# A change to a kernel

A Trainium2 kernel in raw Bass for eight cores. Each change is traced through the code before it is run; then its result is given, and at the end why.

## The inputs

The reference program's inputs, by name, type and shape, before any split over the cores:

~~~text
L0_attn_x: float32 [8, 512, 128]
L0_attn_w_qkv: float32 [384, 128]
L0_attn_w_proj: float32 [128, 128]
L0_attn_b_proj: float32 [128]
L0_ffn_Wr: float32 [128, 8]
L0_ffn_br: float32 [8]
L0_ffn_W1: float32 [8, 128, 128]
L0_ffn_b1: float32 [8, 128]
L0_ffn_W2: float32 [8, 128, 128]
L0_ffn_b2: float32 [8, 128]
L1_attn_Wq: float32 [128, 128]
L1_attn_bq: float32 [128]
L1_attn_Wk: float32 [128, 128]
L1_attn_bk: float32 [128]
L1_attn_Wv: float32 [128, 128]
L1_attn_bv: float32 [128]
L1_attn_Wo: float32 [128, 128]
L1_attn_bo: float32 [128]
L1_ffn_w_gate: float32 [352, 128]
L1_ffn_w_up: float32 [352, 128]
L1_ffn_w_down: float32 [128, 352]
~~~

## The kernel

This version passes the check below. Parts that the changes do not touch are left out, as marked.

~~~python
from contextlib import ExitStack
import concourse.bass as bass
from concourse import mybir
CORES = 8
P = 128
T, D = 512, 128
NT = T // P
H, DH = 16, 8
HG = 4
G = H // HG
E = 8
CAP = CORES * T // E
I = 352
IP = 384
IC = IP // P
BLOCK = 16
U = H * NT
LAG = 26
PVLAG = 2
LAST_LAG, LAST_PVLAG = 16, 8
HALF = T // 2
PAIR = 2
S_RING, RING = 2, 3
P_RING = 4
ROWS = 64
# ... lines 26 to 35 left out
EPS = 1e-5
# ... lines 37 to 42 left out
OWN, LAST = 0, CORES
UNITS = range(CORES + 1)
START = [n * U for n in range(CORES)] + [(CORES + 3) * U]
ATTENTION = [(at + 16 * g, (kind, g)) for g in range(G) for at, kind in ((15, "negsplit"), (19, "neg"))]
# ... lines 47 to 52 stand in the diff
    (56, "o"), (58, "osum"), (60, "oscale"))] + [(84, ("open",)), (88, ("oback",)), (90, ("proj",)), (90, ("again",)), (91, ("rest",))]
# ... lines 54 to 57 left out
PREPARE_BESIDE = [
    (-74, ("load",)), (-60, ("stats", 0)), (-58, ("ln", 0)), (-44, ("xT", 0)), (-40, ("q", 0)), (-36, ("q", 1)),
# ... lines 60 to 67 stand in the diff
                (144, ("equal",)), (146, ("rank",)), (148, ("argmax",)), (150, ("tally",))]
EXPERTS = [(138, ("gate",)), (140, ("xg",)), (144, ("maskT",)), (144, ("xgT",))]
# ... lines 70 to 82 stand in the diff
    (92, ("xmax", 0)), (93, ("fqx", 0)), (94, ("fmx", 0)), (95, ("xmax", 1)), (96, ("fqx", 1)), (97, ("fmx", 1)),
    (110, ("xqT", 0)), (111, ("silu", 0)), (111, ("up", 0)), (112, ("silu", 1)), (112, ("up", 1)), (113, ("xqT", 1)),
    (114, ("hid", 0)), (115, ("hid", 1)),
    (116, ("hmax", 0)), (117, ("silu", 2)), (117, ("up", 2)), (118, ("hscale", 0)), (119, ("silu", 3)),
    (119, ("up", 3)), (120, ("hrec", 0)), (121, ("hid", 2)), (122, ("hlow", 0)), (123, ("fqh", 0)), (124, ("hid", 3)),
    (125, ("hmax", 1)), (126, ("hmagic", 0)), (127, ("fmh", 0)), (128, ("hscale", 1)), (129, ("hrec", 1)),
# ... lines 89 to 103 stand in the diff
           (130, ("warm", 5, "hrec1")), (131, ("warm", 5, "hv1")), (133, ("warm", 5, "hm1"))],
}
def halved(kind, unit):
    return OWN < unit < LAST if kind in ("q", "k", "v") else kind == "proj" and unit < LAST - 1
# ... lines 108 to 113 left out
def pieces_of(unit):
    if unit == OWN + 1:
        return sorted([(-START[unit] - 32, ("load",))] + ATTENTION + PROJECT_BESIDE + PREPARE_BESIDE[1:]
                      + ROUTE_BESIDE, key=lambda s: s[0])
# ... lines 118 to 124 stand in the diff
SCHEDULE = sorted(((START[unit] + at, piece, unit) for unit in UNITS for at, piece in pieces_of(unit)),
                  key=lambda s: s[0])
STEPS = range(SCHEDULE[0][0], SCHEDULE[-1][0] + 1)
# ... lines 128 to 134 stand in the diff
    for unit in UNITS:
# ... lines 136 to 139 left out
    for unit in UNITS:
# ... lines 141 to 150 left out
    for unit in UNITS:
# ... lines 152 to 162 left out
    of, turn, wide = {}, 0, 0
    for step in STEPS:
        at = turned_at(step)
# ... lines 166 to 169 left out
        for piece, unit in AT_STEP[step]:
# ... lines 171 to 181 left out
BANK = banks()
SOURCE = {("h", 0, 0): ("xgT",), ("y", 0, 0): ("h", E - 1, 1), ("silu", 0): ("xqT", 0), ("silu", 2): ("xqT", 1), ("down", 0): ("hqT", 1),
          ("down", 1): ("hqT", NT - 1), ("logits",): ("xT", 2)}
# ... lines 185 to 190 left out
def layer_of(unit):
    return int(unit == LAST)
# ... lines 193 to 195 left out
        at = summed_at(step - 2 * half)
# ... lines 197 to 203 left out
def vector_reads_at(step):
    def late(at, piece, unit):
        if piece[0] not in ("proj", "logits") or tile_at(at, 0) is None:
            return 0
        return 4 if piece[0] == "logits" and logits_turned(unit) else 2
    return [(step - n, piece, unit) for n in (4, 2, 0) for piece, unit in AT_STEP.get(step - n, [])
# ... lines 210 to 216 stand in the diff
    return OWN < unit < LAST - 1
def ordinals():
    n, of = {}, {}
# ... lines 220 to 222 left out
    for step in STEPS:
# ... lines 224 to 229 left out
        for unit, block, cols in columns_at(step):
            if cols.stop == T:
                event("block", unit, block)
        for piece, unit in AT_STEP[step]:
# ... lines 234 to 242 left out
def upto(kind, *at):
    return ORDINAL[(kind,) + at] + 1
def times(piece, unit):
    return ORDINAL[("piece", piece), unit] + 1
def fills(piece, unit):
    return ORDINAL[("fill", BANK[piece, unit]), piece, unit] + 1
def two_layers(nc, x, wq0, wk0, wv0, wp0, bp0, wr, br, w1, b1, w2, b2,
               wq1, bq1, wk1, bk1, wv1, bv1, wo1, bo1, wg, wu, wd, earlier, out):
    with ExitStack() as ctx:
        def sb(name, shape, dt=F32):
            return ctx.enter_context(nc.sbuf_tensor(name, shape, dt))
        def sem(name):
            return ctx.enter_context(nc.semaphore(name))
        ident = sb("ident", [P, P])
        identb = sb("identb", [P, P], BF16)
        upto_here = sb("upto_here", [P, P], BF16)
        before = sb("before", [P, P], BF16)
        onesb = sb("onesb", [P, P], BF16)
        iota8 = sb("iota8", [P, NT, E], I32)
        power = sb("power", [P, NT])
# ... lines 263 to 265 left out
        wqk_in = [[sb(f"w{n}{l}_in", [P, P]) for n in "qk"] for l in range(2)]
        wqk = [[sb(f"w{n}{l}", [P, P]) for n in "qk"] for l in range(2)]
        wv = [sb(f"wv{l}", [P, P]) for l in range(2)]
        wo = [sb(f"wo{l}", [P, P]) for l in range(2)]
        bo = [sb(f"bo{l}", [P, P]) for l in range(2)]
        bqk1 = sb("bqk1", [P, 2])
        bq1s = sb("bq1s", [P, 1])
# ... lines 273 to 276 left out
        br_sb = sb("br_sb", [P, E])
        earlier_sb = sb("earlier_sb", [P, CORES])
# ... lines 279 to 284 left out
        wamax, wscale, wrec = (sb(f"w{n}", [P, 3, IP // BLOCK]) for n in ("amax", "scale", "rec"))
# ... lines 286 to 298 left out
        oT = sb("oT", [P, T])
        qk_f = sb("qk_f", [P, 2, T])
        qk_rest = sb("qk_rest", [P, 2, T])
        parts = sb("parts", [P, 2 * 3, T], BF16)
        x0 = x2 = sb("x_before", [P, NT, D])
        x1 = x3 = sb("x_after", [P, NT, D])
# ... lines 305 to 310 stand in the diff
        rstd = sb("rstd", [P, 4, NT])
        xc = xq = sb("xc", [P, NT, D])
        xg = sb("xg", [P, NT, D])
        xgT = sb("xgT", [P, T])
        xn = sb("xn", [P, NT, D])
        xT = sb("xT", [P, T])
        xT_routed = sb("xT_routed", [P, T])
        logitT = sb("logitT", [P, P])
        logit_wide = sb("logit_wide", [P, NT, SQUARE])
        logit = logit_wide[:, :, 0:E]
        behind = sb("behind", [P, NT, E])
        top = sb("top", [P, NT])
        equal = sb("equal", [P, NT, E])
        rank = sb("rank", [P, NT, E])
        first = sb("first", [P, NT])
        mask = sb("mask", [P, NT, E])
        own_mask = sb("own_mask", [P, NT, E])
        own_maskb = sb("own_maskb", [P, NT, E], BF16)
        tally = sb("tally", [P, NT, E])
        tallyb = sb("tallyb", [P, NT, E], BF16)
# ... lines 331 to 335 left out
        taken = sb("taken", [P, NT])
# ... lines 337 to 342 left out
        silu2, hm, y_out, hq = (free[:, at:at + n * w].rearrange("p (n w) -> p n w", n=n)
                                for at, n, w in ((0, NT, I), (NT * I, NT, I), (2 * NT * I, NT, D),
# ... lines 345 to 354 stand in the diff
        half_square = sb("half_square", [P, NT])
# ... lines 356 to 358 left out
        raw, wval, wmagic = (sb(name, [P, 3, IP])[:] for name in ("raw", "wval", "wmagic"))
        wgrid = wval
# ... lines 361 to 364 left out
        ps_side = [bank(f"ps_ring{n}")[:] for n in range(RING)]
# ... lines 366 to 371 left out
        qkv_weights_in = sem("qkv_weights_in")
        raw_in = sem("raw_in")
        bo_in = sem("bo_in")
        weights_in = [sem(f"weights_in{n}") for n in range(2)]
# ... lines 376 to 379 left out
        w_ready = sem("w_ready")
# ... lines 381 to 389 left out
        stats_ready = sem("stats_ready")
# ... lines 391 to 398 left out
        copied = [sem(f"copied{n}") for n in range(BANKS)]
        var_ready = sem("var_ready")
        rstd_ready = [sem(f"rstd_ready{n}") for n in range(4)]
        xn_ready = [sem(f"xn_ready{n}") for n in range(4)]
        parts_ready = [sem(f"parts_ready_{n}") for n in "qk"]
        qk_rows = [[sem(f"qk_rows{s}{g}") for g in range(G)] for s in range(2)]
        placed = [sem(f"placed{l}") for l in range(2)]
        xb_ready = sem("xb_ready")
        shifted_ready = sem("shifted_ready")
        expl_ready = sem("expl_ready")
        mask_ready = sem("mask_ready")
# ... lines 410 to 416 stand in the diff
        xrec_ready = sem("xrec_ready")
# ... lines 418 to 430 left out
        SCALE = (float(DH) ** -0.5, float(D) ** -0.5)
        N_FIRST, N_CONSTS = 3, 6
        raw_loads = [(n, c, w[P * c:min(P * (c + 1), I), :]) for n, w in ((0, wg), (1, wu)) for c in range(IC)]
        qkv_loads = [(wqk_in[0][0], wq0), (wqk_in[0][1], wk0), (wv[0], wv0)]
        loads = [[(dst[:], src) for dst, src in of] for of in (
            ((wo[0], wp0), (wr_sb, wr), (br_sb, br.partition_broadcast(P)), (earlier_sb, earlier.partition_broadcast(P)),
             (w1_sb, w1), (w2_sb, w2), (b1_sb, b1)),
            ((wqk_in[1][0], wk1), (wqk_in[1][1], wq1), (wv[1], wv1), (wo[1], wo1),
             (bo[1], bo1.partition_broadcast(P)), (bv1_sb, bv1.partition_broadcast(P))))]
# ... lines 440 to 446 left out
        def by_group(w, g):
            return w.rearrange("k (d g b a) -> k g a d b", g=G, b=2, a=2)[:, g]
# ... lines 449 to 456 left out
        def bcast(m, n):
            return m.unsqueeze(len(m.shape)).to_broadcast(list(m.shape) + [n])
        def blocks(m, d):
            return m.rearrange("p t (b k) -> p t b k", k=BLOCK)
        def wait_copied(engine, piece, unit):
            engine.wait_ge(copied[BANK[piece, unit]], fills(piece, unit))
# ... lines 463 to 465 left out
        def wait_filled(engine, piece, unit):
            engine.wait_ge(filled[BANK[piece, unit]], fills(piece, unit))
# ... lines 468 to 487 left out
        def split_in_three(engine, op, part, src, rest, done, first=True):
# ... lines 489 to 503 left out
        def elementwise(engine, op, step, piece, unit):
# ... lines 505 to 508 left out
            if kind == "ln":
                n = piece[1]
                if op is nc.vector:
                    engine.wait_ge(rstd_ready[n], times(piece, unit))
                    for t in range(NT):
                        last = op.tensor_scalar(xn[:, t, :], norm_of(n, unit)[:, t, :], moments[:, n, t, 0:1],
# ... lines 515 to 520 stand in the diff
                last.then_inc(xn_ready[n], 1)
            if kind in ("qsplit", "ksplit"):
# ... lines 523 to 536 left out
            if kind == "xb":
                if unit == 0:
                    engine.wait_ge(bo_in, 16)
                if unit == LAST:
                    engine.wait_ge(weights_in[1], 16 * len(loads[1]))
# ... lines 542 to 547 stand in the diff
            if kind == "xg":
                engine.wait_ge(gate_ready, 1)
                op.tensor_tensor(xg[:], xn[:], bcast(gate[:], D), ALU.mult).then_inc(xg_ready, 1)
# ... lines 551 to 644 left out
        def _(pool):
# ... lines 646 to 682 left out
            for step in STEPS:
                for piece, unit in AT_STEP[step]:
# ... lines 685 to 694 left out
                    if kind == "negsplit":
# ... lines 696 to 701 left out
                        neg = negmax[:, unit % 2, first:last].rearrange("p (h t a) -> p a h t", a=2, t=NT)
                        split_in_three(pool, gp, lambda n: negparts_by_part[:, n, :, hs], neg, negrest[:, :, hs],
                                       negparts_ready)
                    if kind == "place":
# ... lines 706 to 719 stand in the diff
                        gp.tensor_scalar(var_eps[:, 3, :], sumsq[:], 1.0 / D, EPS, ALU.mult, ALU.add)
                        pool.drain()
                        gp.tensor_tensor(rstd[:, 3, :], var_eps[:, 3, :], power[:], ALU.pow)
                        pool.drain()
# ... lines 724 to 728 left out
                        gp.memset(hq[:, :, I:IP], 0.0).then_inc(hq_padded, 1)
                    if kind == "wval":
                        pool.wait_ge(w_scaled, 1)
# ... lines 732 to 744 stand in the diff
                        elementwise(pool, gp, step, piece, unit)
# ... lines 746 to 748 left out
        def _(act):
# ... lines 750 to 755 left out
            for step in STEPS:
# ... lines 757 to 765 left out
                for piece, unit in AT_STEP[step]:
# ... lines 767 to 770 left out
                    if kind == "neg":
# ... lines 772 to 774 left out
                        sc.activation(negT[sent, :], ps[sent, 0:P // 2].bitcast(BF16), ACT.Copy)\
                          .then_inc(ps_copied, 1)
                    if kind == "xqT":
                        tokens = slice(HALF * piece[1], HALF * (piece[1] + 1))
# ... lines 779 to 790 stand in the diff
                          .then_inc(copied[bank], 1)
                    if kind in ("xT", "xgT"):
                        dst = xgT if kind == "xgT" else xT_routed if piece == ("xT", 2) else xT
                        wait_filled(act, piece, unit)
                        sc.activation(dst[:], ps[:], ACT.Copy).then_inc(ps_copied, 1)
# ... lines 796 to 812 stand in the diff
                        wait_filled(act, piece, unit)
                        sc.activation(vx[unit % 2][:, tiles_of(piece), :, 0:DH],
                                      ps[:].rearrange("p (t h j) -> p t h j", t=NT, j=DH)[:, tiles_of(piece)],
                                      ACT.Copy).then_inc(ps_copied, 1)
# ... lines 817 to 851 left out
        def _(pe):
            te = nc.tensor
            pe.wait_ge(consts_ready, N_FIRST)
            def wait_side_free(step, piece, unit):
                wait_bank_free(pe, piece, unit)
# ... lines 857 to 863 stand in the diff
                for t in tiles:
                    last = te.transpose(ps[:, P * t:P * (t + 1)], src(t), ident[:])
                last.then_inc(ps_filled, 1)
# ... lines 867 to 869 left out
            def event(name, unit):
# ... lines 871 to 881 stand in the diff
                    "hamax0": (hamax_ready, 1), "hamax1": (hamax_ready, 2),
                    "hrec0": (hrec_ready, 1), "hrec1": (hrec_ready, 2), "hv1": (hv_ready, 2), "hm1": (hm_ready, 2),
                }[name]
            for step in STEPS:
# ... lines 886 to 941 left out
                        last.then_inc(block_done, 1)
# ... lines 943 to 949 stand in the diff
                            wait_copied(pe, ("turned", U - 1), unit if step > START[unit] else unit - 1)
                        pe.wait_ge(*event(piece[2], unit))
                        keep_warm(piece[1])
                    if kind == "neg":
                        pe.wait_ge(negparts_ready, 3 * upto("neg", unit, piece[1]))
# ... lines 955 to 971 stand in the diff
                        for t in range(NT):
                            last = te.matmul(ps[:, P * t:P * (t + 1)], oT[:, P * t:P * (t + 1)], wo[1][:],
                                             start=False, stop=(t == NT - 1))
                        last.then_inc(ps_filled, 1)
                    elif kind == "proj":
                        if unit == 0:
                            pe.wait_ge(weights_in[0], 16 * len(loads[0]))
                        pe.wait_ge(oT_ready, unit + 1)
                        for t in range(NT)[tiles_of(piece)]:
                            last = te.matmul(ps[:, P * t:P * (t + 1)], oT[:, P * t:P * (t + 1)], wo[layer][:],
# ... lines 982 to 988 stand in the diff
                            pe.wait_ge(placed[layer], 1)
                        te.matmul(ps[:, tokens_of(piece)], wqk[layer]["qk".index(kind)][:], xT[:, tokens_of(piece)],
                                  start=True, stop=True)\
                          .then_inc(ps_filled, 1)
# ... lines 993 to 1000 left out
                    if kind == "logits" and logits_turned(unit):
# ... lines 1002 to 1004 left out
                        last.then_inc(ps_filled, 1)
                    elif kind == "logits":
                        for t in range(NT):
                            last = te.matmul(ps[:, E * t:E * (t + 1)], xT_routed[:, P * t:P * (t + 1)], wr_sb[:],
# ... lines 1009 to 1022 stand in the diff
                        pe.wait_ge(consts_ready, N_CONSTS)
                        for t in range(NT):
                            last = te.transpose(ps[0:E, P * t:P * (t + 1)], own_mask[:, t, :], ident[:])
                        last.then_inc(ps_filled, 1)
# ... lines 1027 to 1057 left out
                    if kind == "down":
# ... lines 1059 to 1062 left out
                                                 start=(c == 0), stop=(c == IC - 1))
# ... lines 1064 to 1070 stand in the diff
                                                ident[0:rows, 0:rows])
                        last.then_inc(ps_filled, 1)
        @block.vector
        def _(dve):
# ... lines 1075 to 1096 left out
            for step in STEPS:
# ... lines 1098 to 1103 left out
                for at, piece, unit in vector_reads_at(step):
# ... lines 1105 to 1136 left out
                    if kind == "oscale":
# ... lines 1138 to 1140 left out
                        ve.tensor_tensor(o_sb[:, :, values].rearrange("p b (n d) -> p b n d", n=WITH),
                                         pv_turned[:, :, 0:WITH * DH].rearrange("p b (n d) -> p b n d", n=WITH),
                                         bcast(rsum[:], DH), ALU.mult).then_inc(o_scaled, 1)
# ... lines 1144 to 1150 stand in the diff
                        ts = tiles_of(piece)
                        ve.tensor_tensor(after[:, ts, :], ps[:].rearrange("p (t d) -> p t d", t=NT)[:, ts, :],
                                         xb[slot][:, ts, :], ALU.add)\
                          .then_inc(ps_copied, 1)
# ... lines 1155 to 1159 left out
                    if kind == "logits":
                        if unit == OWN:
                            dve.wait_ge(weights_in[0], 16 * len(loads[0]))
                        if logits_turned(unit):
# ... lines 1164 to 1169 stand in the diff
                                             br_sb[:].unsqueeze(1).to_broadcast([P, NT, E]), ALU.add)\
                              .then_inc(ps_copied, 1)
# ... lines 1172 to 1192 left out
                    if kind == "tally":
                        dve.wait_ge(where_ready, unit + 1)
                        chosen = bcast(first[:], E)
                        if unit == OWN:
                            ve.tensor_tensor(own_mask[:], behind[:], chosen, ALU.is_equal)
                            ve.tensor_tensor(own_maskb[:], behind[:], chosen, ALU.is_equal).then_inc(mask_ready, 1)
# ... lines 1199 to 1209 stand in the diff
                        dve.drain()
                        ve.reciprocal(gate[:], esum[:]).then_inc(gate_ready, 1)
                    if kind == "count":
                        wait_filled(dve, piece, unit)
                        ve.scalar_tensor_tensor(out=keep[:], in0=ps[:, 0:NT * E].rearrange("p (t e) -> p t e", t=NT),
                                                scalar=float(CAP), in1=own_mask[:], op0=ALU.is_lt, op1=ALU.mult)\
# ... lines 1216 to 1226 stand in the diff
                        ps, ps_copied = ps_side[BANK[("y", t, a), unit]], copied[BANK[("y", t, a), unit]]
                        if a == 0:
                            ve.tensor_scalar(routed[:, t, :], ps[:, 0:D], gate[:, t:t + 1], None, ALU.mult)\
                              .then_inc(ps_copied, 1)
                        else:
                            dve.drain()
                            ve.scalar_tensor_tensor(out=routed[:, t, :], in0=ps[:, 0:D], scalar=gate[:, t:t + 1],
# ... lines 1234 to 1251 stand in the diff
                        wait_filled(dve, ("proj",), unit)
# ... lines 1253 to 1342 left out
    for core in range(CORES):
# ... lines 1344 to 1353 left out
~~~

## The check

Each version is built for the chip and then run in the instruction-level simulator with its race detector on. The run must end, and the outputs must be finite and agree with the reference within bounds. A version can fail by a data race, a semaphore race, a deadlock, NaN or inf, wrong values, a read of memory that it has not written, or a refusal by the build. The simulator fills memory that was never written with NaN and refuses most reads of bytes that still belong to an earlier tile. The race detector takes semaphore waits and drains, with what follows from them, as order. Queue order serves between TensorE's matmuls and transposes, except in the row-tile case below; on another engine it does not order a compute instruction's write after an earlier compute instruction's read, whatever the distance. It also counts as data races, when nothing orders them, two engines on one PSUM bank and 32-partition quadrant, reads included; two matmuls from different row tiles of one tiling mode into one bank and quadrant; and two Pool instructions in which different Q7 cores both read or both write the same 16 partitions, the cores being counted from each operand's start partition. A wait on an engine's compute instruction covers its earlier compute instructions. Most reads of SBUF or PSUM bytes last written under another tensor's name are refused, padding included.

## Change 1, to the kernel above

~~~diff
--- before.py
+++ after.py
@@ -47,6 +47,8 @@
 ATTENTION += [(at + 16 * (WITH * f + WITH - 1), (kind, f)) for f in range(G // WITH) for at, kind in (
     (44, "o"), (46, "osum"), (48, "oscale"))] + [(98, ("oback",))]
 PROJECT = [(100, ("proj",))]
+PROJECT_LAST = [(94, ("open",)), (100, ("proj",)), (101, ("projT",)), (101, ("square",)), (102, ("deviation",)),
+                (103, ("copyT",))]
 PROJECT_BESIDE = [(104, ("proj", 0)), (108, ("proj", 1))]
 ATTENTION_LAST = [(at + 8 * q, (kind, q)) for q in range(H // PAIR) for at, kind in ((7, "negsplit"), (11, "neg"))]
 ATTENTION_LAST += [(at + 26 * f, (kind, f)) for f in range(G // WITH) for at, kind in (
@@ -60,8 +62,7 @@
     (-32, ("qsplit",)), (-32, ("k", 0)), (-28, ("k", 1)), (-24, ("ksplit",)), (-14, ("xb",)), (-8, ("v", 0)),
     (-4, ("v", 1)), (-11, ("rows", 0)), (-5, ("rows", 1)), (7, ("rows", 2)), (21, ("rows", 3)),
 ]
-ROUTE = [(102, ("stats", 2)), (104, ("ln", 2)), (113, ("xT", 2)), (117, ("logits",)), (119, ("top",)),
-         (121, ("equal",)), (123, ("rank",)), (125, ("argmax",)), (127, ("tally",))]
+ROUTE = [(117, ("logits",)), (119, ("top",)), (121, ("equal",)), (123, ("rank",)), (125, ("argmax",)), (127, ("tally",))]
 ROUTE_OWN = [(112, ("stats", 2)), (114, ("ln", 2)), (128, ("xT", 2)), (132, ("logits",)), (135, ("top",)),
              (137, ("equal",)), (139, ("rank",)), (141, ("argmax",)), (143, ("tally",))]
 ROUTE_BESIDE = [(112, ("stats", 2)), (114, ("ln", 2)), (128, ("xT", 2)), (136, ("logits",)), (141, ("top",)),
@@ -70,13 +71,16 @@
 HSTEP = ([2 * U + at for at in (48, 52)] + [n * U + at for n in (3, 4) for at in (4, 12, 16, 48, 52)]
          + [5 * U + at for at in (4, 12, 16, 48)])
 EXPERTS += [(at, ("h", n // 2, n % 2)) for n, at in enumerate(HSTEP)]
-YSTEP = {(t, a): (5 * U + 52, 6 * U + 12, 6 * U + 48, 6 * U + 52)[2 * t + a] if t < 2 else (LAST - 1) * U + 101
+YSTEP = {(t, a): (5 * U + 52, 6 * U + 12, 6 * U + 48, 6 * U + 52)[2 * t + a] if t < 2 else (LAST - 1) * U + (69, 75, 80, 85)[2 * t + a - 4]
          for t in range(NT) for a in range(2)}
 EXPERTS += [(at, ("y", *n)) for n, at in YSTEP.items()]
-EXPERTS += [(at + (13 if n[0] > 1 else 3), ("gated", *n)) for n, at in YSTEP.items()]
+EXPERTS += [(at + 3, ("gated", *n)) for n, at in YSTEP.items()] + [(60, ("centre", 0))]
+BOTH = START[LAST - 1] - START[LAST]
 PREPARE_LAST = [
-    (-60, ("count",)), (-59, ("x2",)), (-43, ("stats", 1)), (-42, ("ln", 1)), (-38, ("xT", 1)), (-36, ("k",)),
-    (-35, ("q",)), (-34, ("qsplit",)), (-34, ("ksplit",)), (-31, ("v",)), (-30, ("xb",)), (-32, ("xbc",)),
+    (BOTH + 88, ("full",)), (BOTH + 88, ("stats", 1)), (BOTH + 89, ("ln", 1)), (BOTH + 90, ("forms",)),
+    (-60, ("count",)), (-59, ("choose",)), (-38, ("xT", 1)), (-36, ("k",)), (-35, ("q",)),
+    (-34, ("remain", 1)), (-34, ("remain", 0)), (-34, ("middle", 1)), (-34, ("low", 1)), (-34, ("middle", 0)),
+    (-34, ("low", 0)), (-31, ("v",)), (-30, ("x2",)), (-30, ("xb",)), (-29, ("xbc",)),
 ] + [(-33, ("rows", g)) for g in range(G)] + [(-46, ("zeros",))]
 GATED = [
     (92, ("square",)), (93, ("factors",)),
@@ -89,15 +93,15 @@
     (130, ("hlow", 1)), (131, ("fqh", 1)), (132, ("hmagic", 1)), (133, ("fmh", 1)), (134, ("hqT", 0)),
     (135, ("hqT", 1)), (137, ("hqT", 2)), (138, ("hqT", 3)), (139, ("down", 0)), (140, ("down", 1)),
 ]
-WEIGHTS = [(82, ("centre",)), (65, ("wscale",)), (67, ("wval",)), (78, ("wmagic",)), (80, ("wround",)), (103, ("wT", 0)), (118, ("wT", 1)),
-           (122, ("wT", 2))]
+WEIGHTS = [(82, ("centre", 1)), (65, ("wscale",)), (67, ("wval",)), (78, ("wmagic",))]
+WEIGHTS += [(START[LAST] - START[LAST - 1] + at + 8 * n, (kind, n)) for kind, at in (("wround", 8), ("wT", 17))
+            for n in range(3)]
 LATER = [(22, ("loads", 0)), (38, ("loads", 1)), (U + 6, ("biases", 0)), (2 * U + 6, ("biases", 1)),
          (3 * U + 6, ("biases", 2)), (4 * U + 6, ("biases", 3)), (5 * U + 6, ("raw",)), (5 * U + 40, ("place",))]
 WARM = {
     OWN: [(-57, ("warm", 12, "consts")), (-23, ("warm", 16, "v"))],
-    LAST - 1: [(99, ("warm", 5, "turned")), (112, ("warm", 4, "rstd2")), (114, ("warm", 3, "xn2")),
-               (118, ("warm", 5, "logits"))],
-    LAST: [(-59, ("warm", 7, "count")), (-43, ("warm", 5, "stats1")), (-39, ("warm", 4, "rstd1")),
+    LAST - 1: [(118, ("warm", 5, "logits"))],
+    LAST: [(-59, ("warm", 4, "count")),
            (-32, ("warm", 8, "first_q")), (-29, ("warm", 6, "first_v")),
            (94, ("warm", 5, "xrec0")), (95, ("warm", 7, "xm0")),
            (120, ("warm", 5, "hamax0")), (123, ("warm", 5, "hrec0")), (125, ("warm", 5, "hamax1")),
@@ -118,7 +122,7 @@
     beside = [(-50 - 2 * int(s[1][0] == "stats"), s[1]) if unit == OWN + 3 and s[1] in (("stats", 0), ("ln", 0)) else s
               for s in PREPARE_BESIDE]
     return ((ATTENTION_LAST if unit == LAST else ATTENTION)
-            + ([] if unit == LAST else PROJECT_BESIDE if halved("proj", unit) else PROJECT)
+            + ([] if unit == LAST else PROJECT_BESIDE if halved("proj", unit) else PROJECT_LAST if unit == LAST - 1 else PROJECT)
             + (PREPARE_LAST + GATED if unit == LAST else PREPARE if unit == OWN else beside)
             + ([] if unit == LAST else ROUTE_OWN if unit == OWN else ROUTE if unit == LAST - 1 else ROUTE_BESIDE)
             + (EXPERTS + LATER if unit == OWN else []) + (WEIGHTS if unit == LAST - 1 else []) + WARM.get(unit, []))
@@ -128,7 +132,7 @@
 AT_STEP = {step: [] for step in STEPS}
 for _at, _piece, _unit in SCHEDULE:
     AT_STEP[_at].append((_piece, _unit))
-FILLING = ("neg", "proj", "again", "rest", "xT", "q", "k", "v", "logits", "count", "maskT", "xgT", "h", "y", "xqT",
+FILLING = ("neg", "proj", "projT", "again", "rest", "xT", "q", "k", "v", "logits", "count", "maskT", "xgT", "h", "y", "xqT",
            "silu", "up", "hqT", "down", "wT")
 BANKS = RING + S_RING * PAIR
 def tile_at(step, lag):
@@ -210,7 +214,7 @@
             if late(step - n, piece, unit) == n]
 def vector_does(step, piece, unit):
     return (tile_at(step, 0) is None and (step > 0 or unit == OWN)
-            and (piece, unit) not in ((("xb",), OWN), (("ksplit",), LAST), (("fqh", 0), LAST), (("fmh", 0), LAST)))
+            and (piece, unit) not in ((("xb",), OWN), (("fqh", 0), LAST), (("fmh", 0), LAST)))
 def scalar_rounds(step, unit):
     return tile_at(step, 0) is None and (step > 0 or unit == OWN)
 def logits_turned(unit):
@@ -305,6 +309,7 @@
         x1_own = sb("x_after_own", [P, NT, D])
         routed = sb("routed", [P, NT, D])
         xb = [sb(f"xb{s}", [P, NT, D]) for s in range(2)]
+        squares = sb("squares", [P, T])
         stats = sb("stats", [P, NT, 6])
         moments = sb("moments", [P, 4, NT, 2])
         var_eps = sb("var_eps", [P, 4, NT])
@@ -345,10 +350,12 @@
                                                  (2 * NT * I + T, NT, IP)))
         hid, hqT = (hidden[:, at:at + n * w].rearrange("p (n w) -> p n w", n=n)
                     for at, n, w in ((0, NT, I), (NT * I, NT, IP)))
-        wo_c = sb("wo_c", [P, P])
-        bo_c = sb("bo_c", [P, P])
+        wo_c = [sb(f"wo_c{l}", [P, P]) for l in range(2)]
+        bo_c = [sb(f"bo_c{l}", [P, P]) for l in range(2)]
         means_in = sb("means_in", [P, 2, 6])
         means = sb("means", [P, 2, 2])
+        own_norm = sb("own_norm", [P, 2, NT])
+        mean_of = sb("mean_of", [P, 2, NT])
         xbc = sb("xbc", [P, NT, D])
         sumsq = sb("sumsq", [P, NT])
         half_rstd = sb("half_rstd", [P, NT])
@@ -410,7 +417,9 @@
         tally_ready = sem("tally_ready")
         gate_ready = sem("gate_ready")
         xg_ready = sem("xg_ready")
-        centred = sem("centred")
+        centred = [sem(f"centred{l}") for l in range(2)]
+        form_chosen = sem("form_chosen")
+        x2_ready = sem("x2_ready")
         xbc_ready = sem("xbc_ready")
         half_rstd_ready = sem("half_rstd_ready")
         factors_ready = sem("factors_ready")
@@ -515,6 +524,9 @@
                                                 rstd[:, n, t:t + 1], ALU.subtract, ALU.mult)
                 else:
                     engine.drain()
+                    if n == 2 and unit == OWN:
+                        for m, of in enumerate((moments[:, 2, :, 0], rstd[:, 2, :])):
+                            op.tensor_scalar(own_norm[:, m, :], of, 1.0, 0.0, ALU.mult, ALU.add)
                     op.tensor_tensor(xc[:], norm_of(n, unit)[:], bcast(moments[:, n, :, 0], D), ALU.subtract)
                     engine.drain()
                     last = op.tensor_tensor(xn[:], xc[:], bcast(rstd[:, n, :], D), ALU.mult)
@@ -542,6 +554,13 @@
                 if unit >= 2:
                     wait_all_copied(engine, "proj", unit - 2)
                 layer = layer_of(unit)
+                if unit == LAST - 1:
+                    engine.wait_ge(centred[0], 3)
+                    op.tensor_tensor(xb[unit % 2][:], x0[:], bcast(moments[:, 0, :, 0], D), ALU.subtract)
+                    engine.drain()
+                    op.tensor_tensor(xb[unit % 2][:], xb[unit % 2][:],
+                                     bo_c[0][:].unsqueeze(1).to_broadcast([P, NT, D]), ALU.add).then_inc(xb_ready, 1)
+                    return
                 op.tensor_tensor(xb[unit % 2][:], norm_of(layer, unit)[:],
                                  bo[layer][:].unsqueeze(1).to_broadcast([P, NT, D]), ALU.add)\
                   .then_inc(xb_ready, 1)
@@ -706,14 +725,26 @@
                         pool.wait_ge(weights_in[1], 16 * len(loads[1]))
                         for j in range(2):
                             for g in range(G):
-                                last = gp.tensor_copy(wqk[1][j][:, 32 * g:32 * (g + 1)], by_group(wqk_in[1][j], g))
+                                last = gp.tensor_scalar(wqk[1][j][:, 32 * g:32 * (g + 1)], by_group(wqk_in[1][j], g),
+                                                        (SCALE[1], 1.0)[j], 0.0, ALU.mult, ALU.add)
                         last.then_inc(placed[1], 1)
+                    if kind == "deviation":
+                        wait_copied(pool, ("proj",), unit)
+                        gp.tensor_scalar(var_eps[:, 2, :], sumsq[:], 1.0 / D, EPS, ALU.mult, ALU.add)
+                        pool.drain()
+                        gp.tensor_tensor(rstd[:, 2, :], var_eps[:, 2, :], power[:], ALU.pow).then_inc(rstd_ready[2], 1)
                     if kind == "xbc":
-                        pool.wait_ge(centred, 3)
-                        pool.wait_ge(var_ready, upto("var", LAST, 1))
-                        gp.tensor_tensor(xbc[:], x2[:], bcast(moments[:, 1, :, 0], D), ALU.subtract)
+                        pool.wait_ge(x2_ready, 1)
+                        pool.wait_ge(centred[1], 3)
+                        gp.tensor_tensor(mean_of[:, 0, :], moments[:, 1, :, 0], own_norm[:, 0, :], ALU.subtract)
                         pool.drain()
-                        gp.tensor_tensor(xbc[:], xbc[:], bo_c[:].unsqueeze(1).to_broadcast([P, NT, D]), ALU.add)\
+                        gp.tensor_tensor(mean_of[:, 1, :], mean_of[:, 0, :], taken[:], ALU.mult)
+                        pool.drain()
+                        gp.tensor_tensor(mean_of[:, 0, :], mean_of[:, 1, :], own_norm[:, 0, :], ALU.add)
+                        pool.drain()
+                        gp.tensor_tensor(xbc[:], x2[:], bcast(mean_of[:, 0, :], D), ALU.subtract)
+                        pool.drain()
+                        gp.tensor_tensor(xbc[:], xbc[:], bo_c[1][:].unsqueeze(1).to_broadcast([P, NT, D]), ALU.add)\
                           .then_inc(xbc_ready, 1)
                     if kind == "factors":
                         wait_copied(pool, ("again",), unit)
@@ -732,13 +763,14 @@
                         gp.tensor_tensor(blocks(wval, IP), blocks(raw, IP), bcast(wrec[:], BLOCK), ALU.mult)\
                           .then_inc(w_valued, 1)
                     if kind == "wround":
+                        of = slice(piece[1], piece[1] + 1)
                         pool.wait_ge(w_magic, 1)
-                        gp.tensor_tensor(wval, wval, wmagic, ALU.add)
+                        gp.tensor_tensor(wval[:, of], wval[:, of], wmagic[:, of], ALU.add)
                         pool.drain()
-                        gp.tensor_tensor(wval, wval, wmagic, ALU.subtract)
+                        gp.tensor_tensor(wval[:, of], wval[:, of], wmagic[:, of], ALU.subtract)
                         pool.drain()
-                        gp.tensor_tensor(blocks(wgrid, IP), blocks(wval, IP), bcast(wscale[:], BLOCK), ALU.mult)\
-                          .then_inc(w_ready, 1)
+                        gp.tensor_tensor(blocks(wgrid[:, of], IP), blocks(wval[:, of], IP), bcast(wscale[:, of], BLOCK),
+                                         ALU.mult).then_inc(w_ready, 1)
                     if (piece, unit) == (("xb",), OWN):
                         pool.wait_ge(xn_ready[0], 1)
                     if not vector_does(step, piece, unit):
@@ -779,12 +811,14 @@
                         wait_filled(act, piece, unit)
                         sc.activation(xT[:, tokens], ps[:, tokens], ACT.Copy).then_inc(ps_copied, 1)
                     if kind == "square":
-                        bank = BANK[("again",), unit]
-                        wait_filled(act, ("again",), unit)
+                        of = ("again",) if unit == LAST else ("proj",)
+                        bank = BANK[of, unit]
+                        wait_filled(act, of, unit)
                         for t in range(NT):
-                            last = sc.activation(xg[:, t, :], ps_side[bank][:, P * t:P * (t + 1)], ACT.Square,
-                                                 accum_out=sumsq[:, t:t + 1])
+                            last = sc.activation(squares[:, P * t:P * (t + 1)], ps_side[bank][:, P * t:P * (t + 1)],
+                                                 ACT.Square, accum_out=sumsq[:, t:t + 1])
                         last.then_inc(copied[bank], 1)
+                    if kind == "square" and unit == LAST:
                         wait_filled(act, ("rest",), unit)
                         bank = BANK[("rest",), unit]
                         sc.activation(x3[:].rearrange("p t d -> p (t d)"), ps_side[bank][:], ACT.Copy)\
@@ -796,17 +830,21 @@
                     if kind in ("q", "k"):
                         layer, j = layer_of(unit), "qk".index(kind)
                         wait_filled(act, piece, unit)
-                        scale = SCALE[layer] if j == 0 else 1.0
+                        scale = SCALE[0] if j == layer == 0 else 1.0
                         if layer == 1 and j == 0:
                             act.wait_ge(bias_scaled, 1)
                         bias = 0.0 if layer == 0 else bq1s[:] if j == 0 else bqk1[:, 1:2]
                         if scalar_rounds(step, unit):
                             sc.activation(parts[:, 3 * j, :], ps[:], ACT.Identity, bias=bias, scale=scale)\
                               .then_inc(parts_ready[j], 1)
-                        if unit != OWN:
+                        if OWN < unit < LAST:
                             tokens = tokens_of(piece)
                             sc.activation(qk_f[:, j, tokens], ps[:, tokens], ACT.Identity, bias=bias, scale=scale)\
                               .then_inc(ps_copied, 1)
+                    if kind == "middle":
+                        j = piece[1]
+                        wait_copied(act, ("qk"[j],), unit)
+                        sc.activation(parts[:, 3 * j + 1, :], qk_rest[:, j, :], ACT.Copy).then_inc(parts_ready[j], 1)
                     if kind == "v" and unit != LAST:
                         if unit < 2:
                             act.wait_ge(rows_fixed, unit + 1)
@@ -857,7 +895,8 @@
                 if BANK[piece, unit] >= RING and unit > OWN:
                     done = upto("pair", unit if unit == LAST and step > START[LAST] else LAST - 1, U // PAIR - 1)
                     pe.wait_ge(max_done, done)
-                source = ("xT", layer_of(unit)) if piece[0] in ("q", "k", "v") else SOURCE.get(piece)
+                source = (("xT", layer_of(unit)) if piece[0] in ("q", "k", "v") else
+                          ("projT",) if (piece, unit) == (("logits",), LAST - 1) else SOURCE.get(piece))
                 if source and BANK[source, unit] != BANK[piece, unit]:
                     wait_copied(pe, source, unit)
             def turn(ps, ps_filled, src, tiles=range(NT)):
@@ -871,11 +910,9 @@
                 return {
                     "consts": (consts_ready, N_FIRST),
                     "turned": (pv_read, upto("o", unit, G // WITH - 1)),
-                    "v": (qkv_weights_in, 16 * len(qkv_loads)), "xn2": (xn_ready[2], LAST),
-                    "rstd1": (rstd_ready[1], 1), "rstd2": (rstd_ready[2], LAST),
+                    "v": (qkv_weights_in, 16 * len(qkv_loads)),
                     "first_q": (parts_ready[0], 3 * LAST + 1),
                     "first_v": (copied[BANK[("v",), LAST]], fills(("v",), LAST)),
-                    "stats1": (stats_ready, upto("var", LAST, 1)),
                     "logits": (copied[BANK[("logits",), LAST - 1]], fills(("logits",), LAST - 1)),
                     "count": (copied[BANK[("count",), LAST]], fills(("count",), LAST)),
                     "xrec0": (xrec_ready, 1), "xm0": (xm_ready, 1),
@@ -943,7 +980,8 @@
                 for piece, unit in AT_STEP[step]:
                     kind, side, layer = piece[0], BANK.get((piece, unit), 0), layer_of(unit)
                     ps, ps_filled = ps_side[side], filled[side]
-                    if kind in FILLING and (piece, unit) not in ((("proj",), LAST), (("again",), LAST)):
+                    if kind in FILLING and (piece, unit) not in ((("proj",), LAST), (("again",), LAST), (("proj",), LAST - 1),
+                                                                   (("projT",), LAST - 1)):
                         wait_side_free(step, piece, unit)
                     if kind == "warm":
                         if unit > OWN:
@@ -955,17 +993,27 @@
                         te.transpose(ps[:, 0:P // 2].bitcast(BF16),
                                      negparts[:], identb[:]).then_inc(ps_filled, 1)
                     if kind == "open":
-                        pe.wait_ge(xbc_ready, 1)
-                        for of in (("proj",), ("again",)):
+                        pe.wait_ge(*((xbc_ready, 1) if unit == LAST else (xb_ready, unit + 1)))
+                        if unit == LAST - 1:
+                            wait_side_free(step, ("proj",), unit)
+                            te.matmul(ps_side[BANK[("proj",), unit]][:], ident[:],
+                                      xb[unit % 2][:].rearrange("p t d -> p (t d)"), start=True, stop=False)
+                            wait_side_free(step, ("projT",), unit)
+                            for t in range(NT):
+                                te.matmul(ps_side[BANK[("projT",), unit]][:, P * t:P * (t + 1)],
+                                          xb[unit % 2][:, t, :], ident[:], start=(t == 0), stop=False)
+                        for of in (("proj",), ("again",)) if unit == LAST else ():
                             wait_side_free(step, of, unit)
                             te.matmul(ps_side[BANK[of, unit]][:], ident[:], xbc[:].rearrange("p t d -> p (t d)"),
                                       start=True, stop=False)
-                    if kind in ("proj", "again") and unit == LAST:
+                    if kind in ("proj", "again") and unit >= LAST - 1:
                         pe.wait_ge(oT_ready, unit + 1)
                         for t in range(NT):
-                            last = te.matmul(ps[:, P * t:P * (t + 1)], oT[:, P * t:P * (t + 1)], wo_c[:],
+                            last = te.matmul(ps[:, P * t:P * (t + 1)], oT[:, P * t:P * (t + 1)], wo_c[layer][:],
                                              start=False, stop=(t == NT - 1))
                         last.then_inc(ps_filled, 1)
+                    elif kind == "projT":
+                        te.matmul(ps[:], wo_c[layer][:], oT[:], start=False, stop=True).then_inc(ps_filled, 1)
                     elif kind == "rest":
                         pe.wait_ge(xb_ready, unit + 1)
                         te.matmul(ps[:], ident[:], xb[unit % 2][:].rearrange("p t d -> p (t d)"), start=True, stop=False)
@@ -982,7 +1030,7 @@
                                              start=True, stop=True)
                         last.then_inc(ps_filled, 1)
                     if kind == "xT":
-                        pe.wait_ge(xn_ready[piece[1]], times(piece, unit))
+                        pe.wait_ge(*((form_chosen, 1) if unit == LAST else (xn_ready[piece[1]], times(piece, unit))))
                         turn(ps, ps_filled, lambda t: xn[:, t, :])
                     if kind in ("q", "k"):
                         if unit in (OWN, LAST):
@@ -1009,14 +1057,15 @@
                                              start=True, stop=True)
                         last.then_inc(ps_filled, 1)
                     if kind == "count":
-                        pe.wait_ge(tally_ready, 1)
                         for t in range(NT):
                             for of in range(NT):
                                 te.matmul(ps[:, E * t:E * (t + 1)], (upto_here if of <= t else before)[:],
-                                          own_maskb[:, of, :], start=(of == 0), stop=False)
-                            for of in range(NT):
-                                last = te.matmul(ps[:, E * t:E * (t + 1)], onesb[:], tallyb[:, of, :], start=False,
-                                                 stop=(of == NT - 1))
+                                          own_maskb[:, of, :], start=(t == of == 0), stop=False)
+                        pe.wait_ge(tally_ready, 1)
+                        for of in range(NT):
+                            last = te.matmul(ps[:, 0:NT * E].rearrange("p (t e) -> p t e", t=NT), onesb[:],
+                                             tallyb[:, of, :].unsqueeze(1).to_broadcast([P, NT, E]),
+                                             start=False, stop=(of == NT - 1))
                         last.then_inc(ps_filled, 1)
                     if kind == "maskT":
                         pe.wait_ge(mask_ready, 1)
@@ -1064,7 +1113,7 @@
                         last.then_inc(ps_filled, 1)
                     if kind == "wT":
                         n = piece[1]
-                        pe.wait_ge(w_ready, 1)
+                        pe.wait_ge(w_ready, n + 1)
                         for c in range(IC):
                             rows = P if n == 2 else min(P, I - P * c)
                             last = te.transpose(ps[:, P * c:P * c + rows], wgrid[0:rows, n, P * c:P * (c + 1)],
@@ -1144,7 +1193,11 @@
                     if kind == "oback":
                         dve.wait_ge(o_scaled, upto("o", unit, G // WITH - 1))
                         ve.transpose(oT[:], o_sb[:].rearrange("p b j -> p (b j)")).then_inc(oT_ready, 1)
-                    if kind == "proj" and unit != LAST:
+                    if kind == "copyT":
+                        wait_filled(dve, ("projT",), unit)
+                        bank = BANK[("projT",), unit]
+                        ve.tensor_copy(xT_routed[:], ps_side[bank][:]).then_inc(copied[bank], 1)
+                    if kind == "proj" and unit < LAST - 1:
                         wait_filled(dve, piece, unit)
                         dve.wait_ge(xb_ready, unit + 1)
                         after = x1_own if unit == OWN else x1
@@ -1164,6 +1217,14 @@
                             wait_copied(dve, piece, unit)
                             ve.transpose(logit_wide[:].rearrange("p t e -> p (t e)"), logitT[:])\
                               .then_inc(logits_ready, 1)
+                        elif unit == LAST - 1:
+                            wait_filled(dve, piece, unit)
+                            dve.wait_ge(rstd_ready[2], unit + 1)
+                            ve.tensor_tensor(logit, ps[:, 0:NT * E].rearrange("p (t e) -> p t e", t=NT),
+                                             bcast(rstd[:, 2, :], E), ALU.mult)
+                            dve.drain()
+                            ve.tensor_tensor(logit, logit, br_sb[:].unsqueeze(1).to_broadcast([P, NT, E]), ALU.add)\
+                              .then_inc(ps_copied, 1)
                         else:
                             wait_filled(dve, piece, unit)
                             ve.tensor_tensor(logit, ps[:, 0:NT * E].rearrange("p (t e) -> p t e", t=NT),
@@ -1199,11 +1260,11 @@
                         else:
                             ve.tensor_tensor(mask[:], behind[:], chosen, ALU.is_equal)
                             dve.drain()
-                            ve.scalar_tensor_tensor(out=tally[:], in0=mask[:], scalar=earlier_sb[:, unit:unit + 1],
-                                                    in1=tally[:], op0=ALU.mult, op1=ALU.add)
-                        if unit == LAST - 1:
-                            dve.drain()
-                            ve.tensor_copy(tallyb[:], tally[:]).then_inc(tally_ready, 1)
+                            last = ve.scalar_tensor_tensor(out=(tallyb if unit == LAST - 1 else tally)[:], in0=mask[:],
+                                                           scalar=earlier_sb[:, unit:unit + 1], in1=tally[:],
+                                                           op0=ALU.mult, op1=ALU.add)
+                            if unit == LAST - 1:
+                                last.then_inc(tally_ready, 1)
                     if kind == "gate":
                         dve.wait_ge(expl_ready, 1)
                         ve.tensor_reduce(esum[:], expl[:], X, ALU.add)
@@ -1216,11 +1277,41 @@
                           .then_inc(ps_copied, 1)
                         dve.drain()
                         ve.tensor_reduce(taken[:], keep[:], X, ALU.add)
-                    if kind == "x2":
+                    if kind == "full":
+                        dve.drain()
+                        ve.tensor_tensor(x2[:], x1_own[:], routed[:], ALU.add)
+                    if kind == "forms":
+                        dve.wait_ge(xn_ready[2], 1)
+                        for t in range(NT):
+                            ve.tensor_scalar(xg[:, t, :], x1_own[:, t, :], own_norm[:, 0, t:t + 1],
+                                             own_norm[:, 1, t:t + 1], ALU.subtract, ALU.mult)
+                        dve.wait_ge(xn_ready[1], 1)
+                        dve.drain()
+                        ve.tensor_tensor(xc[:], xn[:], xg[:], ALU.subtract)
+                    if kind == "choose":
                         dve.drain()
                         for t in range(NT):
-                            ve.scalar_tensor_tensor(out=x2[:, t, :], in0=routed[:, t, :], scalar=taken[:, t:t + 1],
-                                                    in1=x1_own[:, t, :], op0=ALU.mult, op1=ALU.add)
+                            last = ve.scalar_tensor_tensor(out=xn[:, t, :], in0=xc[:, t, :], scalar=taken[:, t:t + 1],
+                                                           in1=xg[:, t, :], op0=ALU.mult, op1=ALU.add)
+                        last.then_inc(form_chosen, 1)
+                    if kind == "x2":
+                        for t in range(NT):
+                            last = ve.scalar_tensor_tensor(out=x2[:, t, :], in0=routed[:, t, :],
+                                                           scalar=taken[:, t:t + 1], in1=x1_own[:, t, :],
+                                                           op0=ALU.mult, op1=ALU.add)
+                        last.then_inc(x2_ready, 1)
+                    if kind == "remain":
+                        j = piece[1]
+                        bank = BANK[("qk"[j],), unit]
+                        dve.wait_ge(parts_ready[j], 3 * unit + 1)
+                        ve.scalar_tensor_tensor(out=qk_rest[:, j, :], in0=ps_side[bank],
+                                                scalar=bq1s[:] if j == 0 else bqk1[:, 1:2], in1=parts[:, 3 * j, :],
+                                                op0=ALU.add, op1=ALU.subtract).then_inc(copied[bank], 1)
+                    if kind == "low":
+                        j = piece[1]
+                        dve.wait_ge(parts_ready[j], 3 * unit + 2)
+                        ve.tensor_tensor(parts[:, 3 * j + 2, :], qk_rest[:, j, :], parts[:, 3 * j + 1, :],
+                                         ALU.subtract).then_inc(parts_ready[j], 1)
                     if kind == "gated":
                         t, a = piece[1:]
                         wait_filled(dve, ("y", t, a), unit)
@@ -1234,18 +1325,21 @@
                                                     in1=routed[:, t, :], op0=ALU.mult, op1=ALU.add)\
                               .then_inc(ps_copied, 1)
                     if kind == "centre":
-                        dve.wait_ge(weights_in[1], 16 * len(loads[1]))
-                        for n, of in enumerate((wo[1], bo[1])):
+                        l = piece[1]
+                        dve.wait_ge(weights_in[l], 16 * len(loads[l]))
+                        if l == 0:
+                            dve.wait_ge(bo_in, 16)
+                        for n, of in enumerate((wo[l], bo[l])):
                             last = ve.bn_stats(means_in[:, n, :], of[:])
-                        last.then_inc(centred, 1)
-                        dve.wait_ge(centred, 1)
+                        last.then_inc(centred[l], 1)
+                        dve.wait_ge(centred[l], 1)
                         for n in range(2):
                             last = ve.bn_aggr(means[:, n, :], means_in[:, n, :])
-                        last.then_inc(centred, 1)
-                        dve.wait_ge(centred, 2)
-                        for n, (to, of) in enumerate(((wo_c, wo[1]), (bo_c, bo[1]))):
+                        last.then_inc(centred[l], 1)
+                        dve.wait_ge(centred[l], 2)
+                        for n, (to, of) in enumerate(((wo_c[l], wo[l]), (bo_c[l], bo[l]))):
                             last = ve.tensor_scalar(to[:], of[:], means[:, n, 0:1], None, ALU.subtract)
-                        last.then_inc(centred, 1)
+                        last.then_inc(centred[l], 1)
                     if kind in ("xmax", "fqx", "fmx"):
                         ts, of = slice(2 * piece[1], 2 * piece[1] + 2), slice(16 * piece[1], 16 * (piece[1] + 1))
                     if kind == "xmax":
~~~

### Trace

1. Hunks in order.
- `PROJECT_LAST` gives unit 7 open, proj, projT, square, deviation and copyT.
- `ROUTE` loses stats 2, ln 2 and xT 2.
- `YSTEP` moves the last four y pieces to 69, 75, 80 and 85 of unit 7; `centre 0` is added at 60.
- `PREPARE_LAST` is rebuilt with full, stats 1, ln 1 and forms early, then choose, remain, middle and low, and x2 at -30.
- `WEIGHTS` splits wround by three and moves wround and wT; some warm pieces and events go.
- `projT` fills a bank; `squares`, `own_norm`, `mean_of`, `wo_c[2]` and `bo_c[2]` are new.
- New semaphores: `centred[2]`, `form_chosen`, `x2_ready`.
- ln 2 of OWN saves `own_norm`; xb of unit 7 is centred; place scales q's weights; xbc derives its mean.
- The ACT q/k/middle code, PE open/proj/projT/count/wT code, and DVE logits/tally/full/forms/choose/x2/remain/low/centre code change.

2. Numbers: U = 64, START[7] = 448, START[8] = 704, BOTH = -256. So full and stats 1 stand at step 536, ln 1 at 537, forms at 538. The last y is at 533 and its gated piece at 536. The sort is stable and OWN is generated first, so gated precedes full. `full` begins with `dve.drain()`, which closes the read of `routed`.

3. Does full overwrite `x_before` while Pool still reads it as `x0` for unit 7's xb (step 434)? DVE no longer waits on `xb_ready` for unit 7. Pool issues unit 7's negsplit after that xb, PE waits `negparts_ready`, and PE later fills y. DVE waits on that fill in gated, and a wait on a compute instruction covers earlier compute instructions of the engine. This one is ordered.

4. `own_norm`: ln 2 of OWN runs at step 114, a tile step, so Pool takes the else branch and writes it. DVE's forms waits `xn_ready[2], 1`. The old readers of xn, xc and xg precede PE's y fills, so overwriting them in forms and ln 1 is covered.
forms waits `xn_ready[1]` and drains before forming xc. choose drains before writing xn. PE's xT of LAST waits `form_chosen`. With taken 0 or 1, the chosen value is right.

5. Centred projection of unit 7. Pool's xb waits `centred[0], 3`; DVE raises it three times at OWN step 60. PE's open waits `xb_ready, 8`, so `wo_c[0]` is covered too. In the projT bank, start is set only at t = 0; later column ranges find cleared bits and overwrite, then `wo_c.T @ oT` adds. The PSUM page of the Trainium skill states that idiom. Bank numbers come from lines left out.

6. ACT's square reads the proj bank after its fill and increments its copied semaphore once. Pool's deviation waits that, drains, and raises `rstd_ready[2]` from 7 to 8. Logits waits `unit + 1` = 8. copyT waits projT's fill; logits waits its copy through `wait_side_free` when banks differ. If they were equal, the bank-free wait would cover it.

7. count: `start=(t == of == 0)` clears the bank once. Four column groups of 8 follow, then four broadcast matmuls add over all 32 columns. `own_maskb` is read before the tally wait, but PE waited `mask_ready` in maskT. Tally values are small integers, exact in bf16. Sound.

8. q/k of LAST: parts_ready[j] stands at 24, and ACT brings it to 25. remain waits 25, reads one PSUM tensor and one SBUF tensor, which is legal, and raises copied. middle waits copied and gives 26. low waits 26 and gives 27. DVE issues remain 1, remain 0, low 1, low 0, and ACT issues middle 1, middle 0, so no cycle forms. Parts were last read by unit 7's row DMAs, which PE's scores had to follow. The row waits are left out.

9. place: `tensor_scalar` now takes the rearranged `by_group` source against a flat 32-column destination. The old copy took the same pair of patterns; whether this builder call does is not printed, and the Trainium skill does not say. The scale on j = 0 matches the removed activation scale.

10. WEIGHTS: wround n runs at 712 + 8n and wT n at 721 + 8n; PE waits `w_ready, n + 1`, and each wround increments once. Drains stand between its operations. Sound.

11. Pool's xbc waits `x2_ready, 1`, which covers DVE's moments, taken and x2. Its three small mean operations are separated by drains. Sound for Pool.

12. Does DVE itself have such an order for x2? At step 674 the list holds `(-30, ("x2",)), (-30, ("xb",))`. Step 674 is before tile work starts at 704 and after unit 7's tiles, so `vector_does` is true for xb of LAST. DVE first runs four `scalar_tensor_tensor(out=x2[:, t, :] ...)`, the last incrementing `x2_ready`. Then elementwise xb reads `norm_of(layer, unit)` with layer 1. norm_of is left out, but full writes x2 just for stats 1 and ln 1, so it is x2.

13. What waits stand in that xb? `weights_in[1]`, a DMA; `wait_all_copied(engine, "proj", unit - 2)`, unit 6's projection, long done. Neither follows from the four writes. On LAST's path the printed xb branch has no drain and no wait on `x2_ready`. Before the change x2 was written at -59, with the semaphore-tied stats and ln before xb.
The Vector page of the Trainium skill says the pipeline flush after each operation does not make a same-engine read after write safe; the tail can be read stale. So x2's last tile is written and read with nothing printed between. Lines 505 to 508 and the DVE call site are left out; a drain there would close it, and none is seen.

14. Second look at x2's own write: stats 1 and ln 1 read x2 before, and choose's drain at 645 lies between. Its input `taken` is drained there as well. Only the following read is open.

15. Weighing: banks, counts and values hold as far as printed. The open place is DVE's x2 to xb, adjacent at one step, present on every schedule. A smaller risk is place's operand shapes. The forecast is that the detector reports x2 written by DVE and read by DVE's xb without order.

Verdict before the run: it fails with a data race (chance of passing: 42 in 100).

### Result

The version passed the check. It also gave the right result on a Trainium2 chip.

## Why change 1 passed

A near version failed with a data race:

~~~text
PsumBankConflict: PSUM bank conflict (core 0): DVE READ(ps_ring2) and the earlier Activation READ(ps_ring2) both use PSUM bank 7, partitions 0-31, and nothing orders them: the earlier instruction is Activation instruction #645 and engine DVE is only synchronized with Activation instructions through #644.
Prior Instruction I-3235 : ACT Activation out=[dt.float32@qk_f_set+512:[[1024, 128], [1, 512]]] in=[dt.float32@ps_ring2_set:[[512, 128], [1, 512]], dt.float32@bqk1_set+1:[[2, 128], [1, 1]], 1, 0] func=ActivationFunctionType.Identity  update:S[copied2]++1
[cut]
~~~

From that version to this one:

~~~diff
--- before.py
+++ after.py
@@ -838,5 +838,5 @@
                             sc.activation(parts[:, 3 * j, :], ps[:], ACT.Identity, bias=bias, scale=scale)\
                               .then_inc(parts_ready[j], 1)
-                        if unit != OWN:
+                        if OWN < unit < LAST:
                             tokens = tokens_of(piece)
                             sc.activation(qk_f[:, j, tokens], ps[:, tokens], ACT.Identity, bias=bias, scale=scale)\
~~~

The place that the near version broke is the PSUM bank of each of q and k in the last unit. DVE now reads it directly in `remain`, after `dve.wait_ge(parts_ready[j], 3 * unit + 1)`. ACT raises that count with the rounding activation into `parts[:, 3 * j, :]`, so the wait covers that activation and ACT's earlier instructions, but nothing issued after it.

The guard `if OWN < unit < LAST:` keeps ACT from reading the bank again for `qk_f` in the last unit. `middle` reads `qk_rest` from SBUF after `wait_copied`, so only the rounding activation reads the bank on ACT, before DVE.

The near version had `if unit != OWN:`. ACT then issued a second read of the same bank after the counted one. Its message names that instruction: output `qk_f` at +512, bias `bqk1` at +1, so k (j = 1), incrementing `copied2`. DVE is synchronized through #644 and the read is #645, one instruction past the wait. The DVE reader is not printed; it is likely `remain` with j = 1.

The rule is in the stated check and on the PSUM page of the Trainium skill: two engines on one bank and quadrant must be ordered, two reads included. That page measured ACT-read against DVE-read collisions on trn2. The near version on a chip: not run.

The trace in hindsight. Steps 12 and 13 turned `x2` followed by `xb` into the forecast. Step 13 took it that no order exists because no drain is printed, though it says itself that lines 505 to 508 and the DVE call site are left out. Steps 14 and 15 then repeated this as fact, with "Only the following read is open" and "present on every schedule". The passing run reports no race there, so the version does not have that fault as the check counts it. Which line orders the pair, or whether `norm_of` names another buffer, is not printed. The same-engine hazard from the Vector page is real; only its presence here was unproved.

Step 8 visited the right place but counted only `parts_ready` and `copied`. It quoted neither `if OWN < unit < LAST:` nor the bank rule. Comparing the two activations on `ps[:]` in the q/k branch with the wait value 25 would have shown that a second ACT read must not follow, and that the guard removes it. The counts 25, 26 and 27 and the absence of a cycle stand. The steps 536, 645 and 674 also recount correctly.

To carry over. When a reader of a PSUM bank moves to another engine behind a semaphore, list every access that the old engine still issues to that bank after the counted instruction, reads included, and quote the guard that removes each or what orders it against the new reader.
